# A change to a kernel

A Trainium2 kernel in raw Bass. Each change is traced through the code before it is run; then its result is given, and at the end why.

## The inputs

From the reference program:

~~~python
kernel_name = 'mk_prb_d1_jaxref_r8_eb7d6d'
~~~

The reference program's inputs, by name, type and shape:

~~~text
L0_attn_x: float32 [4, 1024, 128]
L0_attn_norm_g: float32 [128]
L0_attn_norm_b: float32 [128]
L0_attn_qw: float32 [128, 128]
L0_attn_kw: float32 [128, 128]
L0_attn_vw: float32 [128, 128]
L0_attn_ow: float32 [128, 128]
L0_attn_ob: float32 [128]
L0_attn_ffn_norm_g: float32 [128]
L0_attn_ffn_norm_b: float32 [128]
L0_attn_w1: float32 [256, 128]
L0_attn_b1: float32 [256]
L0_attn_w2: float32 [128, 256]
L0_attn_b2: float32 [128]
L0_ffn_wqkv: float32 [2, 128, 1536]
L0_ffn_q_scale: float32 [2, 64]
L0_ffn_k_scale: float32 [2, 64]
L0_ffn_wo: float32 [2, 512, 128]
L0_ffn_ln_g: float32 [2, 128]
L0_ffn_ln_b: float32 [2, 128]
L0_ffn_w1: float32 [2, 128, 682]
L0_ffn_b1: float32 [2, 682]
L0_ffn_w2: float32 [2, 341, 128]
L0_ffn_b2: float32 [2, 128]
~~~

## The kernel

This version passes the check below. Parts that the changes do not touch are left out, as marked.

~~~python
from contextlib import ExitStack
import concourse.bass as bass
import numpy as np
from concourse import mybir
F32 = mybir.dt.float32
BF16 = mybir.dt.bfloat16
ALU = mybir.AluOpType
ACT = mybir.ActivationFunctionType
AX = mybir.AxisListType
P = 128
NB = 4
T = 1024
NT = T // P
D = 128
RH, RD = 16, 8
BL = 32
NBL = P // BL
NG = 4
DEPTH = 2
H, DH = 8, 64
INNER = H * DH
WIN = 64
HID = int(D * 4 * 2 / 3)
CHUNKS = [(0, 128), (128, 128), (256, HID - 256)]
NC = len(CHUNKS)
EPS = 1e-5
MASKED = -1e30
C_ID, C_GRP, C_GQ, C_GK, C_BD, C_VM, C_CAUSAL = 0, 128, 256, 384, 512, 640, 768
C_HM = C_CAUSAL + BL
C_GM, C_SD = C_HM + NG, C_HM + 2 * NG
C_END = C_SD + 1
# ... lines 32 to 62 left out
    before = (i[:WIN, None] <= i[None, :WIN])
# ... lines 64 to 71 left out
def need(eng, sem, value):
    if isinstance(value, int) and value <= 0:
        return
    eng.wait_ge(sem, value)
def program(nc, a, out):
    with ExitStack() as ctx:
        def sb(name, shape, dt=F32):
            return ctx.enter_context(nc.sbuf_tensor(name, shape, dt))
        def sem(name):
            return ctx.enter_context(nc.semaphore(name))
# ... lines 82 to 106 left out
        COLS = {"ng": 0, "nb": 1, "ob": 2, "fg": 3, "fb": 4, "b1a": 5, "b2a": 7,
                "lg": 8, "lb": 10, "b2": 12}
        def c(name, k=0):
            return col[:, COLS[name] + k:COLS[name] + k + 1]
        aT = sb("aT", [P, 8, P])
        x = sb("x", [P, NB, NT, D])
        x1T = x[:, :, :, :].rearrange("p b t d -> p b (t d)")
        xnT = sb("xnT", [P, NB, 1 + T])
        x2T = sb("x2T", [P, NB, 1 + T])
        bst = sb("bst", [P, NB, 6])
        mv = sb("mv", [P, NT, NB, 2])
# ... lines 118 to 126 left out
        gsh = [sb(f"gsh{k}", [P, NB]) for k in range(2)]
        hT = sb("hT", [P, NB, P])
        sq = sb("sq", [P, 2 * INNER])
        ss = sb("ss", [P, 2, 2 * H])
# ... lines 131 to 144 left out
        oT = sb("oT", [P, 4, P])
        xr = sb("xr", [P, NB, 1 + P])
        lmv = sb("lmv", [P, NB, 2])
        lbst = sb("lbst", [P, NB, 6])
        lvar = sb("lvar", [P, NB])
        lrs = sb("lrs", [P, NB])
        hn = sb("hn", [P, NB, D])
        hs = hn
        hnT = sb("hnT", [P, NB * P])
        gg = sb("gg", [P, 2, NB * P])
# ... lines 155 to 169 left out
        before = m1[:, 1, :].rearrange("p (u c n) -> p u c n", u=2, c=NBL)
        ayT = m2[:, 1, 0:NB * P]
        afh = xa4[:, :, :, :, :].rearrange("p s c g n -> p s (c g n)")
        att = state
        fin = aqk[:, :, :, :].rearrange("p u g n -> p (u g) n")
        xs = sb("xs", [P, NB, D])
        osb = aqkT[:, :, :, :].rearrange("p u g n -> p (u g) n")
        pQK = ctx.enter_context(nc.psum_tensor("pQK", [P, 1024], F32))
        pV = ctx.enter_context(nc.psum_tensor("pV", [P, 512], F32))
        pT = ctx.enter_context(nc.psum_tensor("pT", [P, 1024], F32))
        pS = ctx.enter_context(nc.psum_tensor("pS", [P, 1024], F32))
        pM = ctx.enter_context(nc.psum_tensor("pM", [P, 512], F32))
        x_ld = [sem(f"x_ld{b}") for b in range(NB)]
        cst_ld, tab_ld, aw_ld, w_ld, gain_ld, col_ld = (
            sem(n) for n in ("cst_ld", "tab_ld", "aw_ld", "w_ld", "gain_ld", "col_ld"))
        memset_done, mask_done = sem("memset_done"), sem("mask_done")
        xst_done, agg_done, st_done, var_done, rstd_done, xn_done, xnt_mm, xnt_ev, cs_done = (
            sem(n) for n in ("xst_done", "agg_done", "st_done", "var_done", "rstd_done", "xn_done", "xnt_mm", "xnt_ev", "cs_done"))
        awt_mm, awt_ev, be_mm, be_done, w1g_done, rope_done = (
            sem(n) for n in ("awt_mm", "awt_ev", "be_mm", "be_done", "w1g_done", "rope_done"))
        gn = [{n: sem(f"gn{k}_{n}") for n in ("agg", "dve", "mm", "var", "rs", "done")} for k in range(2)]
        LS = {n: sem(n) for n in (
            "carried", "v_kept", "h_low", "h_high", "qk_mm", "v_mm", "sq_done", "ss_done", "mul_done", "max_ss", "rn_done", "add_done",
            "qkn_done", "t_mm", "t_ev", "v_ev", "s_mm", "mx_done", "sub_done", "exp_done",
            "pt_mm", "pt_ev", "o_mm", "rec_done", "o_done", "ot_mm", "ot_ev", "wo_mm", "xr_carried", "xr_done", "hs",
            "ln_mm", "ln_bst", "ln_st", "ln_eps", "ln_rs", "hn_done", "hnt_mm", "hnt_ev", "ag_mm", "gelu_done",
            "hf_done", "w2_mm", "x2_done")}
        A = {n: sem(f"a_{n}") for n in (
            "xa", "xa4", "qkv_mm", "sqq", "v", "floor", "rs", "qk", "t_mm", "t_ev", "vx_mm", "vx", "kx", "qx", "st_mm", "sm",
            "kv_mm", "kvm", "before", "y_mm", "yt", "state", "ow_mm", "x1", "cs")}
        G = {n: sem(f"g_{n}") for n in ("xa", "w1_mm", "silu", "w2_mm", "att", "fin", "fin_mm", "xs", "osb", "out")}
        x_steps = a["L0_attn_x"].rearrange("b (t p) d -> t p b d", p=P)
        out_steps = out.rearrange("b (t p) d -> t p b d", p=P)
        block = ctx.enter_context(nc.Block())
        def need_apart(eng, sem, value):
            if isinstance(value, int):
                return need(eng, sem, value)
            register = eng.to_reg(value)
            eng.wait_ge(cst_ld, 32)
            eng.wait_ge(sem, register)
        def step_count(step):
            return NT * step[0] + step[1]
        def count(step, b):
            return NB * step_count(step) + b
        def is_first(step):
            return isinstance(step[1], int) and step[1] == 0
        def is_start(step):
            return step[0] == 0 and is_first(step)
        def at(new, old, k):
            step = new if k >= 0 else old
            return (step, k % NB, count(step, k % NB)) if step else None
        def run_bodies(eng, body, between):
            body((0, 0), None, None)
            body((0, 1), (0, 0), None)
            with eng.Fori(2, NT) as t:
                body((0, t), (0, t - 1), (0, t - 2))
            body((1, 0), (0, NT - 1), (0, NT - 2))
            between()
            body((1, 1), (1, 0), (0, NT - 1))
            with eng.Fori(2, NT) as t:
                body((1, t), (1, t - 1), (1, t - 2))
            body(None, (1, NT - 1), (1, NT - 2))
            body(None, None, (1, NT - 1))
        @block.sync
        def _(sp):
            for b in range(NB):
                sp.dma_start(x[:, b, :, :], a["L0_attn_x"][b].rearrange("(t p) d -> p t d", p=P)).then_inc(x_ld[b], 16)
            sp.dma_start(tab[:, :, :, :], a["k_tab"]).then_inc(tab_ld, 16)
            for l in range(DEPTH):
                sp.dma_start(wqkv[:, l, :], a["L0_ffn_wqkv"][l]).then_inc(w_ld, 16)
                sp.dma_start(wo[:, l, :, :], a["L0_ffn_wo"][l].rearrange("(c p) d -> p c d", p=P)).then_inc(w_ld, 16)
                sp.dma_start(w1[:, l, :], a["L0_ffn_w1"][l]).then_inc(w_ld, 16)
                sp.dma_start(w2[:, l, 0:2, :], a["L0_ffn_w2"][l, 0:2 * P, :].rearrange("(c p) d -> p c d", p=P)).then_inc(w_ld, 16)
                sp.dma_start(w2[0:CHUNKS[2][1], l, 2, :], a["L0_ffn_w2"][l, 2 * P:HID, :]).then_inc(w_ld, 16)
            sp.dma_start(xs[:, :, :], x_steps[0]).then_inc(G["xs"], 16)
            sp.wait_ge(G["osb"], 1)
            sp.dma_start(out_steps[0], osb[:, :, :]).then_inc(G["out"], 16)
            with sp.Fori(1, NT) as t:
                sp.wait_ge(G["out"], 16 * t)
                sp.dma_start(xs[:, :, :], x_steps[t]).then_inc(G["xs"], 16)
                sp.wait_ge(G["osb"], t + 1)
                sp.dma_start(out_steps[t], osb[:, :, :]).then_inc(G["out"], 16)
            sp.wait_ge(G["out"], 16 * NT)
        def pool_slot(eng, new, old, k):
            S = LS
            if new:
                l, t = new
                n = count(new, k)
                src = xnT if l == 0 else x2T
                if k == 0:
                    if l == 1:
                        need_apart(eng, S["x2_done"], t + 1)
                    pool_shift(eng, new, src, 0)
                if k < NB - 1:
                    pool_shift(eng, new, src, k + 1)
                need_apart(eng, S["ss_done"], n + 1)
                eng.tensor_scalar(rn[:, k % 2, :], ss[:, k % 2, :], 1e-24, None, ALU.max).then_inc(S["max_ss"], 1)
                eng.wait_ge(S["max_ss"], n + 1)
                eng.tensor_tensor(rn[:, k % 2, :], rn[:, k % 2, :], half_neg[:, 0:2 * H], ALU.pow).then_inc(S["rn_done"], 1)
            if k == NB - 1 and new and new[0] == 0:
                pool_retention_norm(eng, new[1], 0)
            if old and k == NB - 1:
                ct = step_count(old)
                need_apart(eng, S["ln_st"], NB * ct + NB)
                eng.tensor_scalar(lvar[:, :], lmv[:, :, 1], EPS, None, ALU.add).then_inc(S["ln_eps"], 1)
                eng.wait_ge(S["ln_eps"], ct + 1)
                eng.tensor_tensor(lrs[:, :], lvar[:, :], half_neg[:, 0:NB], ALU.pow).then_inc(S["ln_rs"], 1)
            if new:
                eng.wait_ge(S["mul_done"], 2 * n + 2)
                eng.tensor_tensor(m1[:, k % 2, :], m1[:, k % 2, :], m2[:, k % 2, :], ALU.add).then_inc(S["add_done"], 1)
                eng.wait_ge(S["add_done"], n + 1)
                eng.wait_ge(S["rn_done"], n + 1)
                need(eng, S["t_mm"], n - 1)
                eng.tensor_tensor(qkn[:, k % 2, :].rearrange("p (h d) -> p h d", d=DH),
                                  m1[:, k % 2, :].rearrange("p (h d) -> p h d", d=DH),
                                  rn[:, k % 2, :].unsqueeze(2).broadcast_to([P, 2 * H, DH]),
                                  ALU.mult).then_inc(S["qkn_done"], 1)
            if old and k == 0 and not is_start(old):
                need_apart(eng, S["hs"], 2 * step_count(old))
                if is_first(old):
                    eng.memset(xr[:, :, 0:1], 0.0).then_inc(S["xr_carried"], 1)
                else:
                    eng.tensor_copy(xr[:, :, 0:1], xr[:, :, P:P + 1]).then_inc(S["xr_carried"], 1)
        def pool_shift(eng, step, src, b):
            need_apart(eng, LS["qk_mm"], count(step, b) - 3)
            eng.tensor_copy(hT[0:64, b, :], src[0:64, b, bass.ds(step[1] * P + 1, P)]).then_inc(LS["h_low"], 1)
        def pool_retention_norm(eng, t, b):
            n = 4 * t + b
            need_apart(eng, A["sqq"], 2 * n + 2)
            eng.tensor_scalar(ars[:, b % 2, :], ass[:, b % 2, :], 1e-24, None, ALU.max).then_inc(A["floor"], 1)
            eng.wait_ge(A["floor"], n + 1)
            eng.tensor_tensor(ars[:, b % 2, :], ars[:, b % 2, :], half_neg[:, 0:2], ALU.pow).then_inc(A["rs"], 1)
        def pool_retention(eng, t):
            for b in range(NB):
                pool_mask_qk(eng, t, b)
                if b < NB - 1:
                    pool_retention_norm(eng, t, b + 1)
        def pool_mask_qk(eng, t, b):
            n = 4 * t + b
            shape = [P, NBL, NG, BL]
            eng.wait_ge(A["t_ev"], n + 1)
            need(eng, A["st_mm"], n - 1)
            eng.tensor_tensor(kx[:, b % 2, :, :, :],
                              aqkT[:, b % 2, 1, :].rearrange("p (c n) -> p c n", c=NBL).unsqueeze(2).broadcast_to(shape),
                              place_mask.unsqueeze(1).unsqueeze(3).broadcast_to(shape), ALU.mult).then_inc(A["kx"], 1)
            need(eng, A["y_mm"], n - 1)
            eng.tensor_tensor(qx[:, b % 2, :, :, :],
                              aqkT[:, b % 2, 0, :].rearrange("p (c n) -> p c n", c=NBL).unsqueeze(2).broadcast_to(shape),
                              group_mask.unsqueeze(1).unsqueeze(3).broadcast_to(shape), ALU.mult).then_inc(A["qx"], 1)
        def pool_group_norm(eng, k):
            g = gn[k]
            eng.wait_ge(g["var"], 1)
            eng.tensor_tensor(grs[:, :], gtmp[:, 0, :], half_neg[:, 0:NB], ALU.pow).then_inc(g["rs"], 1)
        @block.gpsimd
        def _(eng):
            eng.memset(half_neg[:, :], -0.5).then_inc(memset_done, 1)
            eng.memset(state[:, :, :], 0.0).then_inc(memset_done, 1)
            eng.memset(xnT[:, :, 0:1], 0.0).then_inc(memset_done, 1)
            eng.memset(x2T[:, :, 0:1], 0.0).then_inc(memset_done, 1)
            for b in range(NB):
                eng.memset(kT[b][:, :, P:P + WIN], 0.0).then_inc(memset_done, 1)
                eng.memset(vmix[b][:, :, 0:DH], 0.0).then_inc(memset_done, 1)
                eng.memset(vown[b][:, :, DH:DH + 1], 1.0).then_inc(memset_done, 1)
                eng.memset(vmix[b][:, :, DH:DH + 1], 1.0).then_inc(memset_done, 1)
            eng.memset(xr[:, :, 0:1], 0.0).then_inc(memset_done, 1)
            eng.wait_ge(memset_done, 5 + 4 * NB)
            eng.wait_ge(st_done, NT)
# ... lines 337 to 340 left out
            eng.wait_ge(tab_ld, 16)
            eng.wait_ge(gain_ld, 16 * 4)
            for l in range(DEPTH):
                for g in range(2):
                    eng.tensor_tensor(rope[l][:, :, g, :], tab[:, :, g, :],
                                      gain[:, l, g, :].unsqueeze(1).broadcast_to([P, NT, DH]),
                                      ALU.mult).then_inc(rope_done, 1)
                    for s in range(2):
                        eng.tensor_tensor(rope[l][:, :, 2 + g, 32 * s:32 * s + 32], tab[:, :, 2 + g, 32 * s:32 * s + 32],
                                          gain[:, l, g, 32 - 32 * s:64 - 32 * s].unsqueeze(1).broadcast_to([P, NT, 32]),
                                          ALU.mult).then_inc(rope_done, 1)
            pool_group_norm(eng, 0)
            def body(new, old, ff):
                for k in range(NB):
                    pool_slot(eng, new, old, k)
                if new and new[0] == 0:
                    pool_retention(eng, new[1])
            run_bodies(eng, body, lambda: pool_group_norm(eng, 1))
        def act_shift(eng, step, b):
            src = xnT if step[0] == 0 else x2T
            need(eng, LS["qk_mm"], count(step, b) - 3)
            eng.activation(hT[64:P, b, :], src[64:P, b, bass.ds(step[1] * P, P)], ACT.Copy).then_inc(LS["h_high"], 1)
        def act_slot(eng, new, old, ff, k):
            S = LS
            if new:
                n = count(new, k)
                if k == 0:
                    if new[0] == 1:
                        eng.wait_ge(S["x2_done"], new[1] + 1)
                    act_shift(eng, new, 0)
                if k < NB - 1:
                    act_shift(eng, new, k + 1)
                if not is_start(new):
                    need(eng, S["o_mm"], n - 3)
                    eng.activation(vmix[k][64:P, :, 0:DH], vown[k][64:P, :, 0:DH], ACT.Copy).then_inc(S["v_kept"], 1)
                    eng.activation(kT[k][:, :, P:P + WIN], kT[k][:, :, WIN:P], ACT.Copy).then_inc(S["carried"], 1)
            turned = at(new, old, k - 2)
            if turned:
                step, b, m = turned
                eng.wait_ge(S["t_mm"], m + 1)
                eng.activation(qT[:, :, :], pT[:, 0:512].rearrange("p (c n) -> p c n", c=4), ACT.Copy).then_inc(S["t_ev"], 1)
                if not is_start(step):
                    eng.wait_ge(S["carried"], m - 3)
                eng.activation(kT[b][:, :, 0:P], pT[:, 512:1024].rearrange("p (c n) -> p c n", c=4), ACT.Copy).then_inc(S["t_ev"], 1)
            if new:
                eng.wait_ge(S["v_mm"], n + 1)
                if not is_start(new):
                    eng.wait_ge(S["v_kept"], n - 3)
                values = pV[:, :].rearrange("p (h d) -> p h d", h=H)
                eng.activation(vown[k][:, :, 0:DH], values, ACT.Copy).then_inc(S["v_ev"], 1)
                eng.activation(vmix[k][0:64, :, 0:DH], values[0:64], ACT.Copy).then_inc(S["v_ev"], 1)
            if k > 0:
                act_output(eng, old, k)
            if ff and ff[0] == 1 and k == 1:
                act_block_ffn(eng, ff[1])
            if ff and k == 0:
                eng.wait_ge(S["hnt_mm"], step_count(ff) + 1)
                eng.activation(hnT[:, :], pM[:, :], ACT.Copy).then_inc(S["hnt_ev"], 1)
            weighted = at(new, old, k - 3)
            if weighted:
                eng.wait_ge(S["pt_mm"], weighted[2] + 1)
                eng.activation(prT[:, :, :], pT[:, :].rearrange("p (h n) -> p h n", h=H), ACT.Copy).then_inc(S["pt_ev"], 1)
            if k == 0:
                if turned:
                    act_exp(eng, b, m)
                if ff:
                    act_gelu(eng, ff)
            if new:
                eng.wait_ge(S["qk_mm"], n + 1)
                need(eng, S["ss_done"], n)
                eng.activation(sq[:, :], pQK[:, :], ACT.Square).then_inc(S["sq_done"], 1)
            if k == 0:
                act_output(eng, old, 0)
            elif turned:
                act_exp(eng, b, m)
            if k == NB - 1 and new and new[0] == 0:
                act_retention_project(eng, new[1], 0)
            if old and k == NB - 1:
                eng.wait_ge(S["xr_done"], count(old, NB - 1) + 1)
                need(eng, S["hnt_mm"], step_count(old))
                eng.activation(hs[0:64, :, :], xr[0:64, :, 1:1 + P], ACT.Copy).then_inc(S["hs"], 1)
                eng.activation(hs[64:P, :, :], xr[64:P, :, 0:P], ACT.Copy).then_inc(S["hs"], 1)
        def act_exp(eng, b, n):
            eng.wait_ge(LS["sub_done"], n + 1)
            eng.activation(pr[:, b % 2, :, :], pr[:, b % 2, :, :], ACT.Exp).then_inc(LS["exp_done"], 1)
        def act_output(eng, step, b):
            if step:
                eng.wait_ge(LS["ot_mm"], count(step, b) + 1)
                eng.activation(oT[:, :, :], pM[:, :].rearrange("p (c n) -> p c n", c=4), ACT.Copy).then_inc(LS["ot_ev"], 1)
        def act_gelu(eng, step):
            S, l, ct = LS, step[0], step_count(step)
            for k, (lo, m) in enumerate(CHUNKS):
                eng.wait_ge(S["ag_mm"], NC * ct + k + 1)
                if k >= 2:
                    eng.wait_ge(S["hf_done"], NC * ct + k - 1)
                pag = pQK if k % 2 == 0 else pT
                eng.activation(gg[0:m, k % 2, :], pag[0:m, 512:1024], ACT.Gelu,
                               bias=b1e[0:m, l, 1, k:k + 1]).then_inc(S["gelu_done"], 1)
        def act_retention_project(eng, t, b):
# ... lines 440 to 443 left out
            eng.activation(xa4[:, b % 2, :, :, :],
                           xa[:, b, :].rearrange("p (c n) -> p c n", c=NBL).unsqueeze(2).broadcast_to(
                               [P, NBL, NG, BL]), ACT.Copy).then_inc(A["xa4"], 1)
            eng.wait_ge(A["qkv_mm"], n + 1)
            need(eng, A["rs"], n - 1)
# ... lines 449 to 452 left out
            need(eng, A["kv_mm"], n - 1)
            eng.activation(av[:, b % 2, :], pV[:, 2 * P:3 * P], ACT.Copy).then_inc(A["v"], 1)
        def act_retention(eng, t):
            for k in range(NB + 1):
                if k < NB:
# ... lines 458 to 460 left out
                    eng.activation(aqkT[:, k % 2, :, :], pS[:, 0:256].rearrange("p (g n) -> p g n", g=2),
                                   ACT.Copy).then_inc(A["t_ev"], 1)
                if k + 1 < NB:
                    act_retention_project(eng, t, k + 1)
                if k > 0:
                    b = k - 1
                    eng.wait_ge(A["y_mm"], 4 * t + b + 1)
                    for g in range(NG):
                        r = slice(BL * g, BL * g + BL)
                        eng.activation(ayT[r, b * P:(b + 1) * P].rearrange("p (c n) -> p c n", c=NBL),
                                       pT[r, 512:1024].rearrange("p (c g n) -> p c g n", c=NBL, g=NG)[:, :, g, :],
                                       ACT.Copy).then_inc(A["yt"], 1)
        def act_block_ffn(eng, t):
            for j in range(2):
                eng.wait_ge(G["w1_mm"], 2 * t + j + 1)
                eng.activation(afh[:, j, :], pQK[:, j * 512:(j + 1) * 512], ACT.Silu, bias=c("b1a", j)).then_inc(G["silu"], 1)
        @block.scalar
        def _(eng):
# ... lines 479 to 484 left out
            def column(name, ap, k=1):
                with nc.allow_non_contiguous_dma(reason="one value per partition"):
                    eng.dma_start(col[:, COLS[name]:COLS[name] + k], ap).then_inc(col_ld, 16)
# ... lines 488 to 502 left out
            for g in range(2):
                eng.wait_ge(awt_mm, g + 1)
                eng.activation(aT[:, 4 * g:4 * g + 4, :], pT[:, 512 * g:512 * g + 512].rearrange("p (k n) -> p k n", k=4),
                               ACT.Copy).then_inc(awt_ev, 1)
            eng.wait_ge(memset_done, 3)
            with eng.Fori(0, NT) as t:
                eng.wait_ge(xnt_mm, t + 1)
                eng.activation(xnT[:, :, bass.ds(t * P + 1, P)], pM[:, :].rearrange("p (b n) -> p b n", b=NB),
                               ACT.Copy).then_inc(xnt_ev, 1)
            eng.wait_ge(memset_done, 5 + 4 * NB)
            eng.wait_ge(be_done, 2)
            eng.wait_ge(col_ld, 16 * 18)
            def body(new, old, ff):
                for k in range(NB):
                    act_slot(eng, new, old, ff, k)
                if new and new[0] == 0:
                    act_retention(eng, new[1])
            run_bodies(eng, body, lambda: None)
        def dve_rotate(eng, step, k, weighted):
            S, (l, t), n = LS, step, count(step, k)
            qk = pQK[:, :].rearrange("p (g h d) -> p g h d", g=2, h=H)
            rot = pQK[:, :].rearrange("p (g h s d) -> p g h s d", g=2, h=H, s=2)[:, :, :, ::-1, :]
            cos = rope[l][:, t, 0:2, :].unsqueeze(2).broadcast_to([P, 2, H, DH])
            sin = rope[l][:, t, 2:4, :].rearrange("p g (s d) -> p g s d", s=2).unsqueeze(2).broadcast_to([P, 2, H, 2, 32])
            eng.wait_ge(S["sq_done"], n + 1)
            need(eng, S["max_ss"], n - 1)
            eng.tensor_reduce(ss[:, k % 2, :], sq[:, :].rearrange("p (h d) -> p h d", d=DH), AX.X,
                              ALU.add).then_inc(S["ss_done"], 1)
            need(eng, S["add_done"], n - 1)
            need(eng, S["qkn_done"], n - 1)
            eng.tensor_tensor(m1[:, k % 2, :].rearrange("p (g h d) -> p g h d", g=2, h=H), qk, cos,
                              ALU.mult).then_inc(S["mul_done"], 1)
            if weighted:
                dve_output(eng, weighted[2])
            eng.tensor_tensor(m2[:, k % 2, :].rearrange("p (g h s d) -> p g h s d", g=2, h=H, s=2), rot, sin,
                              ALU.mult).then_inc(S["mul_done"], 1)
        def dve_scores(eng, b, n):
            S = LS
            eng.wait_ge(S["s_mm"], n + 1)
            sc = pS[:, :].rearrange("p (h n) -> p h n", h=H)
            eng.tensor_reduce(mx[:, :], sc, AX.X, ALU.max).then_inc(S["mx_done"], 1)
            eng.wait_ge(S["mx_done"], n + 1)
            eng.tensor_tensor(pr[:, b % 2, :, :], sc, mx[:, :].unsqueeze(2).broadcast_to([P, H, P]),
                              ALU.subtract).then_inc(S["sub_done"], 1)
        def dve_output(eng, n):
            S = LS
            po = pS[:, :].rearrange("p (g z) -> p g z", g=2)[:, :, 0:4 * (DH + 1)].rearrange("p g (h d) -> p g h d", h=4)
            eng.wait_ge(S["o_mm"], n + 1)
            eng.reciprocal(rec[:, :, :], po[:, :, :, DH]).then_inc(S["rec_done"], 1)
            eng.wait_ge(S["rec_done"], n + 1)
            eng.tensor_tensor(o[:, :].rearrange("p (c g d) -> p g c d", g=2, d=DH), po[:, :, :, 0:DH],
                              rec[:, :, :].unsqueeze(3).broadcast_to([P, 2, 4, DH]), ALU.mult).then_inc(S["o_done"], 1)
        def dve_residual(eng, step, b):
            S, (l, t), n = LS, step, count(step, b)
            src = xnT if l == 0 else x2T
            eng.wait_ge(S["wo_mm"], n + 1)
            if not is_start(step):
                eng.wait_ge(S["xr_carried"], step_count(step))
            eng.tensor_tensor(xr[:, b, 1:1 + P], pM[:, 0:P], src[:, b, bass.ds(t * P + 1, P)],
                              ALU.add).then_inc(S["xr_done"], 1)
        def dve_slot(eng, new, old, ff, k):
            retain = k == NB - 1 and new and new[0] == 0
            if retain:
                dve_retention_in(eng, new[1])
            turned = at(new, old, k - 2)
            if turned:
                dve_scores(eng, turned[1], turned[2])
            if ff and k == 0:
                dve_ln_apply(eng, ff)
                dve_ffn(eng, ff)
            weighted = at(new, old, k - 3)
            if new:
                dve_rotate(eng, new, k, weighted)
            elif weighted:
                dve_output(eng, weighted[2])
            if old:
                dve_residual(eng, old, k)
            if ff and ff[0] == 1:
                (dve_block_in, dve_block_out, dve_final, lambda *_: None)[k](eng, ff[1])
            if retain:
                dve_retention_qk(eng, new[1], 0)
            if old and k == NB - 1:
                dve_ln(eng, old)
        def dve_ln(eng, step):
            S, ct = LS, step_count(step)
            eng.wait_ge(S["ln_mm"], ct + 1)
            for b in range(NB):
                eng.bn_stats(lbst[:, b, :], pM[:, b * D:(b + 1) * D]).then_inc(S["ln_bst"], 1)
            need_apart(eng, S["ln_bst"], NB * ct + NB)
            for b in range(NB):
                eng.bn_aggr(lmv[:, b, :], lbst[:, b, :]).then_inc(S["ln_st"], 1)
        def dve_ln_apply(eng, step):
            S, ct = LS, step_count(step)
            eng.wait_ge(S["ln_rs"], ct + 1)
            for b in range(NB):
                eng.tensor_scalar(hn[:, b, :], pM[:, b * D:(b + 1) * D], lmv[:, b, 0:1], lrs[:, b:b + 1],
                                  ALU.subtract, ALU.mult).then_inc(S["hn_done"], 1)
        def dve_ffn(eng, step):
            S, (l, t), ct = LS, step, step_count(step)
            for k, (lo, m) in enumerate(CHUNKS):
                pag = pQK if k % 2 == 0 else pT
                eng.wait_ge(S["gelu_done"], NC * ct + k + 1)
                eng.scalar_tensor_tensor(out=hf[0:m, k, :], in0=pag[0:m, 0:512], scalar=b1e[0:m, l, 0, k:k + 1],
                                         in1=gg[0:m, k % 2, :], op0=ALU.add, op1=ALU.mult).then_inc(S["hf_done"], 1)
            eng.wait_ge(S["w2_mm"], ct + 1)
            dst = x2T[:, :, bass.ds(t * P + 1, P)] if l == 0 else fin[:, :, :]
            eng.scalar_tensor_tensor(out=dst, in0=pM[:, :].rearrange("p (b n) -> p b n", b=NB), scalar=c("b2", l),
                                     in1=xr[:, :, 1:1 + P], op0=ALU.add, op1=ALU.add).then_inc(S["x2_done"], 1)
        def dve_retention_in(eng, t):
            need(eng, A["qkv_mm"], 4 * t)
            for b in range(NB):
                eng.tensor_scalar(xa[:, b, :], xnT[:, b, bass.ds(t * P + 1, P)], gsc[0][:, b:b + 1], gsh[0][:, b:b + 1],
                                  ALU.mult, ALU.add).then_inc(A["xa"], 1)
        def dve_retention_qk(eng, t, b):
            n = 4 * t + b
            eng.wait_ge(A["rs"], n + 1)
            eng.wait_ge(A["v"], n + 1)
            need(eng, A["kv_mm"], n - 1)
            for g, dec in enumerate((decay_q, decay_k)):
                eng.scalar_tensor_tensor(out=aqk[:, b % 2, g, :], in0=pV[:, g * P:(g + 1) * P],
                                         scalar=ars[:, b % 2, g:g + 1], in1=dec, op0=ALU.mult,
                                         op1=ALU.mult).then_inc(A["qk"], 1)
        def dve_retention(eng, t):
# ... lines 626 to 655 left out
            eng.wait_ge(A["ow_mm"], t + 1)
            eng.scalar_tensor_tensor(out=x1T[:, :, bass.ds(t * P, P)], in0=pS[:, 512:1024].rearrange("p (b n) -> p b n", b=NB),
                                     scalar=c("ob"), in1=xnT[:, :, bass.ds(t * P + 1, P)], op0=ALU.add,
                                     op1=ALU.add).then_inc(A["x1"], 1)
            eng.wait_ge(A["x1"], t + 1)
            for b in range(NB):
                eng.bn_stats(cbst[1][:, b, t, :], x1T[:, b, bass.ds(t * P, P)]).then_inc(A["cs"], 1)
        def dve_block_in(eng, t):
            for b in range(NB):
                eng.tensor_scalar(xa[:, b, :], x1T[:, b, bass.ds(t * P, P)], gsc[1][:, b:b + 1], gsh[1][:, b:b + 1],
                                  ALU.mult, ALU.add).then_inc(G["xa"], 1)
        def dve_block_out(eng, t):
            eng.wait_ge(G["w2_mm"], t + 1)
            eng.scalar_tensor_tensor(out=att[:, :, :], in0=pM[:, :].rearrange("p (b n) -> p b n", b=NB), scalar=c("b2a"),
                                     in1=x1T[:, :, bass.ds(t * P, P)], op0=ALU.add, op1=ALU.add).then_inc(G["att"], 1)
            eng.wait_ge(LS["x2_done"], NT + t + 1)
            eng.wait_ge(G["att"], t + 1)
            eng.tensor_tensor(fin[:, :, :], fin[:, :, :], att[:, :, :], ALU.add).then_inc(G["fin"], 1)
        def dve_final(eng, t):
            eng.wait_ge(G["fin_mm"], t + 1)
            eng.wait_ge(G["xs"], 16 * t + 16)
            eng.tensor_tensor(osb[:, :, :], pM[:, :].rearrange("p (b d) -> p b d", b=NB), xs[:, :, :],
                              ALU.add).then_inc(G["osb"], 1)
        def dve_group_norm(eng, k, gain_col, bias_col):
# ... lines 680 to 684 left out
            def then(ins):
                steps[0] += 1
                ins.then_inc(g["dve"], 1)
                eng.wait_ge(g["dve"], steps[0])
            then(eng.tensor_copy(cst2[:, 0, :], cmv[:, :, 0]))
            then(eng.tensor_tensor(cst2[:, 1, :], cmv[:, :, 0], cmv[:, :, 0], ALU.mult))
# ... lines 691 to 702 left out
        def _(eng):
# ... lines 704 to 716 left out
            def normalize(half):
                for u in range(2):
                    t = 2 * half + u
                    need(eng, xnt_mm, 2 * half)
                    for b in range(NB):
                        eng.tensor_scalar(xn[:, u, b, :], x[:, b, t, :], mv[:, t, b, 0:1], rstd[:, t, b:b + 1],
                                          ALU.subtract, ALU.mult).then_inc(xn_done, 1)
# ... lines 724 to 726 left out
            with eng.Fori(0, NT) as t:
                eng.wait_ge(xnt_ev, t + 1)
                for b in range(NB):
                    eng.bn_stats(cbst[0][:, b, t, :], xnT[:, b, bass.ds(t * P + 1, P)]).then_inc(cs_done, 1)
            eng.wait_ge(cs_done, NB * NT)
            eng.wait_ge(w_ld, 16 * 5 * DEPTH)
# ... lines 733 to 742 left out
            def body(new, old, ff):
                for k in range(NB):
                    dve_slot(eng, new, old, ff, k)
                if new and new[0] == 0:
                    dve_retention(eng, new[1])
            def between():
                eng.wait_ge(A["cs"], NB * NT)
                dve_group_norm(eng, 1, c("fg"), c("fb"))
            run_bodies(eng, body, between)
        def pe_turn(eng, b, n):
            S = LS
            eng.wait_ge(S["qkn_done"], n + 1)
            need(eng, S["t_ev"], 2 * n)
            need(eng, S["pt_ev"], n - 1)
            for j in range(8):
                mm = eng.transpose(pT[:, j * P:(j + 1) * P], qkn[:, b % 2, j * P:(j + 1) * P], ident)
            mm.then_inc(S["t_mm"], 1)
        def pe_scores(eng, step, b, n):
            S = LS
# ... lines 762 to 764 left out
            if b == 2:
                eng.wait_ge(A["x1"], step[1] + 1 if step[0] == 0 else NT)
            mask = mask16[:, 0 if is_first(step) else 1, :].unsqueeze(1).broadcast_to([P, 4, P])
            for g in range(2):
                eng.matmul(pS[:, g * 512:(g + 1) * 512], mask16[:, 2, :], mask, start=True, stop=False,
                           skip_group_check=True)
            kk = kT[b]
            for j in range(4):
                for g in range(2):
                    r = slice(64 * g, 64 * g + 64)
                    col0 = g * 512 + j * P
                    for w in range(2):
                        if w == 0:
                            for s, lo in enumerate((0, P)):
                                mm = eng.matmul(pS[0:64, col0 + 64 * s:col0 + 64 * s + 64], qT[r, j, 0:64],
                                                kk[r, j, lo:lo + 64], start=False, stop=True, skip_group_check=True)
                        else:
                            mm = eng.matmul(pS[64:P, col0:col0 + P], qT[r, j, 64:P], kk[r, j, 0:P],
                                            start=False, stop=True, skip_group_check=True)
            mm.then_inc(S["s_mm"], 1)
        def pe_turn_weights(eng, b, n, turned):
            S = LS
            eng.wait_ge(S["exp_done"], n + 1)
            need(eng, S["pt_ev"], n)
            if turned:
                eng.wait_ge(S["t_ev"], 2 * (n + 2))
            for j in range(8):
                mm = eng.transpose(pT[:, j * P:(j + 1) * P], pr[:, b % 2, j, :], ident)
            mm.then_inc(S["pt_mm"], 1)
        def pe_values(eng, b, n, turned):
            S = LS
# ... lines 796 to 800 left out
            for i in range(H):
                g, j = i // 4, i % 4
                for w in range(2):
                    col0 = g * 512 + j * (DH + 1)
                    mm = eng.matmul(pS[64 * w:64 * w + 64, col0:col0 + DH + 1], prT[:, i, 64 * w:64 * w + 64],
                                    (vown if w else vmix)[b][:, 2 * j + g, :], start=(j == 0), stop=True,
                                    skip_group_check=True)
            mm.then_inc(S["o_mm"], 1)
        def pe_turn_output(eng, n):
            S = LS
            eng.wait_ge(S["o_done"], n + 1)
            need(eng, S["xr_done"], n)
            for j in range(4):
                mm = eng.transpose(pM[:, j * P:(j + 1) * P], o[:, j * P:(j + 1) * P], ident)
            mm.then_inc(S["ot_mm"], 1)
        def pe_wo(eng, l, n):
            eng.wait_ge(LS["ot_ev"], n + 1)
            for j in range(4):
                mm = eng.matmul(pM[:, 0:P], wo[:, l, j, :], oT[:, j, :], start=(j == 0), stop=(j == 3))
            mm.then_inc(LS["wo_mm"], 1)
        def pe_slot(eng, new, old, ff, k):
            S = LS
            block_ffn = ff and ff[0] == 1
            turned = at(new, old, k - 2)
            weighted = at(new, old, k - 3)
            if turned:
                pe_turn(eng, turned[1], turned[2])
            if new:
                l, n = new[0], count(new, k)
                eng.wait_ge(S["h_low"], n + 1)
                eng.wait_ge(S["h_high"], n + 1)
                need(eng, S["v_ev"], 2 * n)
                eng.matmul(pV[:, :], hT[:, k, :], wqkv[:, l, 1024:1536], start=True, stop=True).then_inc(S["v_mm"], 1)
            if k > 0 and old:
                if k == 2 and block_ffn:
                    eng.wait_ge(G["att"], ff[1] + 1)
                if k == 3 and block_ffn:
                    eng.wait_ge(G["osb"], ff[1] + 1)
                pe_turn_output(eng, count(old, k))
            if k == 1 and block_ffn:
                need(eng, S["mul_done"], 2 * n if new else 0)
                eng.wait_ge(G["xa"], 4 * ff[1] + 4)
                for j in range(2):
                    eng.matmul(pQK[:, j * 512:(j + 1) * 512], aT[:, 4 + j, :], xa[:, :, :], start=True,
                               stop=True).then_inc(G["w1_mm"], 1)
            if turned:
                pe_scores(eng, *turned)
            if k == 0 and ff:
                ct = step_count(ff)
                eng.wait_ge(S["hn_done"], NB * ct + NB)
                for b in range(NB):
                    mm = eng.transpose(pM[:, b * P:(b + 1) * P], hn[:, b, :], ident)
# ... lines 853 to 857 left out
            if new:
                need(eng, S["mul_done"], 2 * n)
                if k == 1 and block_ffn:
                    eng.wait_ge(G["silu"], 2 * ff[1] + 2)
                for g in range(2):
                    mm = eng.matmul(pQK[:, g * 512:(g + 1) * 512], hT[:, k, :], wqkv[:, l, g * 512:(g + 1) * 512],
                                    start=True, stop=True)
                mm.then_inc(S["qk_mm"], 1)
            if k == 0 and old:
                if ff:
                    eng.wait_ge(S["x2_done"], step_count(ff) + 1)
                pe_turn_output(eng, count(old, 0))
            if k > 0 and old:
                pe_wo(eng, old[0], count(old, k))
            if k == NB - 1 and new and new[0] == 0:
                pe_retention_project(eng, new[1], 0)
            if weighted:
                pe_values(eng, weighted[1], weighted[2], turned)
            if k == 0 and old:
                pe_wo(eng, old[0], count(old, 0))
            if k == 1 and block_ffn:
                eng.wait_ge(G["silu"], 2 * ff[1] + 2)
                if old:
                    eng.wait_ge(S["xr_done"], count(old, 1) + 1)
                for j in range(2):
                    mm = eng.matmul(pM[:, :], aT[:, 6 + j, :], afh[:, j, :], start=(j == 0), stop=(j == 1))
                mm.then_inc(G["w2_mm"], 1)
            if k == 2 and block_ffn:
                eng.wait_ge(G["fin"], ff[1] + 1)
                if old:
                    eng.wait_ge(S["xr_done"], count(old, 2) + 1)
                for b in range(NB):
                    mm = eng.transpose(pM[:, b * P:(b + 1) * P], fin[:, b, :], ident)
                mm.then_inc(G["fin_mm"], 1)
            if k == NB - 1 and old:
                eng.wait_ge(S["hs"], 2 * step_count(old) + 2)
                for b in range(NB):
                    mm = eng.transpose(pM[:, b * P:(b + 1) * P], hs[:, b, :], ident)
                mm.then_inc(S["ln_mm"], 1)
        def pe_ffn(eng, step, weighted):
            S, l, ct = LS, step[0], step_count(step)
            eng.wait_ge(S["hnt_ev"], ct + 1)
            last = isinstance(step[1], int) and ct == DEPTH * NT - 1
            eng.wait_ge(S["mul_done"], 2 * NB * (ct + (1 if last else 2)))
            if weighted:
                eng.wait_ge(S["pt_ev"], weighted[2] + 1)
            for k, (lo, m) in enumerate(CHUNKS):
                pag = pQK if k % 2 == 0 else pT
                if k == 2:
                    eng.wait_ge(S["hf_done"], NC * ct + 1)
# ... lines 908 to 915 left out
        def pe_retention_project(eng, t, b):
            n = 4 * t + b
            if b == 0:
                eng.wait_ge(A["xa"], 4 * t + 4)
                eng.wait_ge(LS["v_ev"], 2 * (4 * t + 4))
            need(eng, A["qk"], 2 * n)
            eng.matmul(pV[:, 0:3 * P], xa[:, b, :], aT[:, 0:3, :], start=True, stop=True).then_inc(A["qkv_mm"], 1)
        def pe_retention(eng, t):
            eng.wait_ge(LS["pt_ev"], 4 * t + 1)
            eng.wait_ge(LS["o_done"], 4 * t + 1)
            for k in range(NB + 1):
# ... lines 927 to 935 left out
                if k < NB:
# ... lines 937 to 942 left out
                    if k == 0:
                        eng.wait_ge(LS["mul_done"], 8 * t + 8)
                    need(eng, A["kvm"], n)
                    for c_ in range(NBL):
                        rows = slice(0, (c_ + 1) * BL)
                        mm = eng.matmul(pQK[:, 512 + c_ * P:512 + (c_ + 1) * P], aqk[rows, k % 2, 1, :], av[rows, k % 2, :],
                                        start=True, stop=True)
                    mm.then_inc(A["kv_mm"], 1)
                if k > 0:
# ... lines 952 to 956 left out
                    for c_ in range(NBL):
                        cols = slice(512 + c_ * P, 512 + (c_ + 1) * P)
                        eng.matmul(pT[:, cols], vx[:, b % 2, c_, :], sm[:, b % 2, c_, :, :], start=True, stop=False)
                        mm = eng.matmul(pT[:, cols], before[:, b % 2, c_ - 1, :] if c_ else state[:, b, :],
                                        qx[:, b % 2, c_, :, :], start=False, stop=True)
                    mm.then_inc(A["y_mm"], 1)
# ... lines 963 to 973 left out
        def pe_group_norm(eng, k):
            eng.wait_ge(gn[k]["dve"], 3)
            eng.matmul(pV[:, 0:2 * NB], group_avg, cst2[:, :, :], start=True, stop=True).then_inc(gn[k]["mm"], 1)
        @block.tensor
        def _(eng):
# ... lines 979 to 984 left out
            def transpose_normalized(half):
                for u in range(2):
                    t = 2 * half + u
                    eng.wait_ge(xn_done, 4 * t + 4)
                    need(eng, xnt_ev, t)
                    for b in range(NB):
                        mm = eng.transpose(pM[:, b * P:(b + 1) * P], xn[:, u, b, :], ident)
                    mm.then_inc(xnt_mm, 1)
# ... lines 993 to 999 left out
                    for k, (lo, m) in enumerate(CHUNKS):
                        at = 64 + (l * 2 + s) * NC + k
                        mm = eng.matmul(pV[0:m, at:at + 1], w1[:, l, s * HID + lo:s * HID + lo + m], c("lb", l),
                                        start=True, stop=True)
            mm.then_inc(be_mm, 1)
            eng.wait_ge(be_done, 2)
            pe_group_norm(eng, 0)
            eng.wait_ge(gn[0]["done"], 1)
            eng.wait_ge(w1g_done, DEPTH)
            eng.wait_ge(awt_ev, 2)
            eng.wait_ge(xnt_ev, NT)
            eng.wait_ge(mask_done, 1)
            eng.wait_ge(memset_done, 5 + 4 * NB)
            def body(new, old, ff):
                for k in range(NB):
                    pe_slot(eng, new, old, ff, k)
                if new and new[0] == 0:
                    pe_retention(eng, new[1])
            def between():
                eng.wait_ge(LS["v_ev"], 2 * (4 * NT + 4))
                pe_group_norm(eng, 1)
            run_bodies(eng, body, between)
_INS = ["L0_attn_x", "L0_attn_norm_g", "L0_attn_norm_b", "L0_attn_qw", "L0_attn_kw", "L0_attn_vw", "L0_attn_ow",
        "L0_attn_ob", "L0_attn_ffn_norm_g", "L0_attn_ffn_norm_b", "L0_attn_w1", "L0_attn_b1", "L0_attn_w2",
        "L0_attn_b2", "L0_ffn_wqkv", "L0_ffn_q_scale", "L0_ffn_k_scale", "L0_ffn_wo", "L0_ffn_ln_g", "L0_ffn_ln_b",
        "L0_ffn_w1", "L0_ffn_b1", "L0_ffn_w2", "L0_ffn_b2"]
def kernel(**inputs):
    import concourse.bacc as _bacc
    from concourse.bass_utils import run_bass_kernel_spmd as _run
    nc = _bacc.Bacc("TRN2", target_bir_lowering=False, num_devices=1)
    cst, tab, mask = constants()
    arrays = {"k_cst": cst, "k_tab": tab, "k_mask": mask}
    arrays.update({n: np.ascontiguousarray(inputs[n]) for n in _INS})
    aps = {n: nc.dram_tensor("in_" + n, v.shape, mybir.dt.from_np(v.dtype), kind="ExternalInput").ap()
           for n, v in arrays.items()}
    out = nc.dram_tensor("out_0", (NB, T, D), F32, kind="ExternalOutput").ap()
    program(nc, aps, out)
    r = _run(nc, [{"in_" + n: v for n, v in arrays.items()}], core_ids=[0])
    return r.results[0]["out_0"]
~~~

## The check

Each version is built for the chip and then run in the instruction-level simulator with its race detector on. The run must end, and the outputs must be finite and agree with the reference within bounds. A version can fail by a data race, a semaphore race, a deadlock, NaN or inf, wrong values, a read of memory that it has not written, or a refusal by the build. The simulator fills memory that was never written with NaN and refuses most reads of bytes that still belong to an earlier tile.

## Change 1, to the kernel above

~~~diff
--- before.py
+++ after.py
@@ -189,7 +189,7 @@
             sem(n) for n in ("awt_mm", "awt_ev", "be_mm", "be_done", "w1g_done", "rope_done"))
         gn = [{n: sem(f"gn{k}_{n}") for n in ("agg", "dve", "mm", "var", "rs", "done")} for k in range(2)]
         LS = {n: sem(n) for n in (
-            "carried", "v_kept", "h_low", "h_high", "qk_mm", "v_mm", "sq_done", "ss_done", "mul_done", "max_ss", "rn_done", "add_done",
+            "carried", "v_kept", "h_ready", "qk_mm", "v_mm", "sq_done", "ss_done", "mul_done", "max_ss", "rn_done", "add_done",
             "qkn_done", "t_mm", "t_ev", "v_ev", "s_mm", "mx_done", "sub_done", "exp_done",
             "pt_mm", "pt_ev", "o_mm", "rec_done", "o_done", "ot_mm", "ot_ev", "wo_mm", "xr_carried", "xr_done", "hs",
             "ln_mm", "ln_bst", "ln_st", "ln_eps", "ln_rs", "hn_done", "hnt_mm", "hnt_ev", "ag_mm", "gelu_done",
@@ -252,16 +252,14 @@
             sp.wait_ge(G["out"], 16 * NT)
         def pool_slot(eng, new, old, k):
             S = LS
+            if old and k == 0 and not is_start(old):
+                need_apart(eng, S["hs"], 2 * step_count(old))
+                if is_first(old):
+                    eng.memset(xr[:, :, 0:1], 0.0).then_inc(S["xr_carried"], 1)
+                else:
+                    eng.tensor_copy(xr[:, :, 0:1], xr[:, :, P:P + 1]).then_inc(S["xr_carried"], 1)
             if new:
-                l, t = new
                 n = count(new, k)
-                src = xnT if l == 0 else x2T
-                if k == 0:
-                    if l == 1:
-                        need_apart(eng, S["x2_done"], t + 1)
-                    pool_shift(eng, new, src, 0)
-                if k < NB - 1:
-                    pool_shift(eng, new, src, k + 1)
                 need_apart(eng, S["ss_done"], n + 1)
                 eng.tensor_scalar(rn[:, k % 2, :], ss[:, k % 2, :], 1e-24, None, ALU.max).then_inc(S["max_ss"], 1)
                 eng.wait_ge(S["max_ss"], n + 1)
@@ -284,15 +282,6 @@
                                   m1[:, k % 2, :].rearrange("p (h d) -> p h d", d=DH),
                                   rn[:, k % 2, :].unsqueeze(2).broadcast_to([P, 2 * H, DH]),
                                   ALU.mult).then_inc(S["qkn_done"], 1)
-            if old and k == 0 and not is_start(old):
-                need_apart(eng, S["hs"], 2 * step_count(old))
-                if is_first(old):
-                    eng.memset(xr[:, :, 0:1], 0.0).then_inc(S["xr_carried"], 1)
-                else:
-                    eng.tensor_copy(xr[:, :, 0:1], xr[:, :, P:P + 1]).then_inc(S["xr_carried"], 1)
-        def pool_shift(eng, step, src, b):
-            need_apart(eng, LS["qk_mm"], count(step, b) - 3)
-            eng.tensor_copy(hT[0:64, b, :], src[0:64, b, bass.ds(step[1] * P + 1, P)]).then_inc(LS["h_low"], 1)
         def pool_retention_norm(eng, t, b):
             n = 4 * t + b
             need_apart(eng, A["sqq"], 2 * n + 2)
@@ -359,7 +348,9 @@
         def act_shift(eng, step, b):
             src = xnT if step[0] == 0 else x2T
             need(eng, LS["qk_mm"], count(step, b) - 3)
-            eng.activation(hT[64:P, b, :], src[64:P, b, bass.ds(step[1] * P, P)], ACT.Copy).then_inc(LS["h_high"], 1)
+            for rows, back in ((slice(0, 64), 0), (slice(64, P), 1)):
+                eng.activation(hT[rows, b, :], src[rows, b, bass.ds(step[1] * P + 1 - back, P)],
+                               ACT.Copy).then_inc(LS["h_ready"], 1)
         def act_slot(eng, new, old, ff, k):
             S = LS
             if new:
@@ -565,18 +556,21 @@
             if retain:
                 dve_retention_in(eng, new[1])
             turned = at(new, old, k - 2)
+            if ff and k == 0:
+                dve_ln_apply(eng, ff)
             if turned:
                 dve_scores(eng, turned[1], turned[2])
             if ff and k == 0:
-                dve_ln_apply(eng, ff)
                 dve_ffn(eng, ff)
+            if k > 0 and old:
+                dve_residual(eng, old, k)
             weighted = at(new, old, k - 3)
             if new:
                 dve_rotate(eng, new, k, weighted)
             elif weighted:
                 dve_output(eng, weighted[2])
-            if old:
-                dve_residual(eng, old, k)
+            if k == 0 and old:
+                dve_residual(eng, old, 0)
             if ff and ff[0] == 1:
                 (dve_block_in, dve_block_out, dve_final, lambda *_: None)[k](eng, ff[1])
             if retain:
@@ -827,8 +821,7 @@
                 pe_turn(eng, turned[1], turned[2])
             if new:
                 l, n = new[0], count(new, k)
-                eng.wait_ge(S["h_low"], n + 1)
-                eng.wait_ge(S["h_high"], n + 1)
+                eng.wait_ge(S["h_ready"], 2 * n + 2)
                 need(eng, S["v_ev"], 2 * n)
                 eng.matmul(pV[:, :], hT[:, k, :], wqkv[:, l, 1024:1536], start=True, stop=True).then_inc(S["v_mm"], 1)
             if k > 0 and old:
@@ -1018,6 +1011,7 @@
             def between():
                 eng.wait_ge(LS["v_ev"], 2 * (4 * NT + 4))
                 pe_group_norm(eng, 1)
+                eng.wait_ge(gn[1]["dve"], 4)
             run_bodies(eng, body, between)
 _INS = ["L0_attn_x", "L0_attn_norm_g", "L0_attn_norm_b", "L0_attn_qw", "L0_attn_kw", "L0_attn_vw", "L0_attn_ow",
         "L0_attn_ob", "L0_attn_ffn_norm_g", "L0_attn_ffn_norm_b", "L0_attn_w1", "L0_attn_b1", "L0_attn_w2",
~~~

### Trace

1. Diff, in order.
 - Semaphores `h_low` and `h_high` become one, `h_ready`.
 - In `pool_slot` the `xr` carry (column 0 of `xr`, `xr_carried`) moves to the front; the `hT[0:64]` shifts and the `x2_done` wait go.
 - `pool_shift` is deleted.
 - `act_shift` copies both halves of `hT[:, b, :]` and increments `h_ready` twice.
 - `dve_slot`: `dve_ln_apply` moves before `dve_scores`; `dve_residual` for k > 0 moves before `dve_rotate`.
 - `pe_slot` waits `h_ready >= 2 * n + 2`.
 - `between` on the tensor queue adds `eng.wait_ge(gn[1]["dve"], 4)`.

2. Shift indices. Low rows: `step[1] * P + 1 - 0`, the same columns that Pool read. High rows: `+ 1 - 1`, column t*128, as before. At t=0 low reads 1..128 and high reads 0..127; at t=7 low reads 897..1024 of 1025. Both row slices start at 0 and 64 and are SBUF, legal for ScalarE. Values are unchanged.

3. Count of `h_ready`. Each (step, b) gives two increments, in order 0,1,2,3 per step: slot 0 shifts b=0 and 1, slot 1 shifts 2, slot 2 shifts 3. For n=0 the wait is 2, for n=5 it is 12, for n=63 it is 128. All increments come from ScalarE, whose queue is strict FIFO, so 2n+2 cannot be met by a later pair. Neither old name remains in the printed code.

4. Does ScalarE have the source data? Layer 1 keeps `eng.wait_ge(S["x2_done"], new[1] + 1)`; (0,t) raises `x2_done` to t+1 and writes columns t*P+1..t*P+128, exactly the low range. Layer 0 reads `xnT`, written by ScalarE itself; the prologue then waits `be_done` and `col_ld`. The highest high-half read already touched tile 7's columns 897..1023, so the low half adds only column 1024 of that same instruction. The overwrite of `hT[:, b]` waits `qk_mm >= n - 3`, which is completion of item n-4; its V matmul was issued earlier and matmuls complete in order.

5. Does the earlier Pool carry deadlock? It waits `hs >= 2 * step_count(old)`. Pool's previous slot 3 already waited for `ln_st` of the step before `old`; that needs `ln_mm`, and PE issues it after `hs >= 2*ct + 2`, the same number. The condition already holds. For old=(0,1): `hs >= 2`. `xr[:, :, P:P+1]` is rewritten only after DVE's `xr_carried` wait of 1. For old=(1,0) the memset branch makes count 8, matching `step_count`=8.

6. `dve_ln_apply` before `dve_scores`. It needs `ln_rs` of ff, raised by Pool in the previous body's slot 3, with nothing from this body. It reads `pM`; PE's first write of `pM` in slot 0 follows its `hn_done` wait. Was anyone using `hn_done` as proof that `pS` had been read? `pe_values` in slot 0 writes `pS`; its waits are left out. In body ((0,1),(0,0),None) there is no ff and no `hn_done`, yet it has the same hazard, so the passing code needs a guard of its own there.

7. Residual before rotate, k > 0: is there a cycle? Slot k, old k: `wo_mm` needs `ot_ev`, `ot_mm`, `o_done(old,k)`. `dve_output` in slot k-1 handles at(k-1-3), which is old k, so it is already done. `pe_turn_output` also needs `xr_done >= count(old,k)`: residual k-1, done. PE issues `pe_wo` after the slot's QK matmul, which needs `mul_done >= 2n`, the previous rotate. ScalarE's `act_output` precedes the Square, and its earlier waits on PE (`t_mm`, `v_mm`, `o_mm`, `qk_mm >= n-2`) come from PE work before it. At k=1 with block FFN, PE waits `silu` before QK; `act_block_ffn` follows only `act_output` and needs `w1_mm`, whose `xa` comes from DVE slot 0. No edge needs this slot's rotate.

8. Slot 0: PE issues `pe_wo(old,0)` after `pe_values`, and old 0's output was computed in the prior slot 3. The diff keeps residual 0 after rotate, as before. In the tail body (new None), slot 1 uses old 1, output in slot 0; slot 3 has no weighted item. It closes. All residual writes of `xr` still follow `dve_ffn`'s read in slot 0.

9. Orders lost when `xr_done` no longer implies the rotate. `pQK` overwrites wait `mul_done` explicitly. `pS`: in slots 1 to 3 `pe_turn_output` waits `o_done(old,k)` ahead of `pe_scores`. In slot 0 of a layer-1 body, `pe_scores` overwrites what `dve_output` of prior slot 3 reads; formerly `ln_mm`'s `hs` wait implied that. Lines 762 to 764 are left out, so whether `o_done` is waited there is not visible. In layer 0 `pe_retention` waits `o_done >= 4t+1`. This remains a residual risk.

10. Orders lost with Pool's shift. PE's `h_low` wait used to come behind Pool's `rope` build and `pool_group_norm`. DVE reads `rope`; `rope_done` has no printed waiter, so any waiter lies in left-out lines such as 733 to 742. For the second group norm: PE writes `pV[:, 0:8]`, DVE reads it, and the next `v_mm` in body (1,1) overwrites `pV`. Pool's wait on `var` formerly held that back. The new wait on `dve` at 4 replaces it: `pe_group_norm` waits 3 before the matmul, so increment 4 is the first DVE step after those three. The `then` helper waits each step. Lines 691 to 702 are left out, so it is not visible that this step is the sole reader of `pV`.

11. Can that wait hang? DVE's group norm follows `A["cs"] >= 32`, complete in layer 0, and the matmul has been issued. `var` and `rs` with Pool add no PE dependency. PE therefore waits only on work that proceeds.

12. Weighing. Counts, slices and queue orders close on printed lines. The riskiest new access is body (1,1)'s V matmul over `pV`, closed by `eng.wait_ge(gn[1]["dve"], 4)` as far as can be seen. Less visible are the `pS` write in slot 0 of layer 1 and the `rope` read; an unordered `pS` write would show as a data race. The forecast is a pass.

Verdict before the run: it passes the check (chance of passing: 79 in 100).

### Result

The version passed the check.

## Why change 1 passed

A near version failed with a data race:

~~~text
PsumBankConflict: PSUM bank conflict (core 0): DVE READ(pV) and the earlier PE WRITE(pV) both use PSUM bank 2, partitions 0-31, and nothing orders them: the earlier instruction is PE instruction #3242 and engine DVE is only synchronized with PE instructions through #3233.
Prior Instruction I-5064 :  PE Matmult wait:S[v_ev]>=72 out=[dt.float32@pV_set:[[512, 128], [1, 512]]] in=[dt.float32@wqkv_set+2560:[[3072, 128], [1, 512]], dt.float32@hT_set:[[512, 128], [1, 128]]] start_tensor_calc=True stop_tensor_calc=True tile_size=(128, 128) tile_position=(0, 0)  update:S[v_mm]++1
[cut]
~~~

From that version to this one:

~~~diff
--- before.py
+++ after.py
@@ -1012,4 +1012,5 @@
                 eng.wait_ge(LS["v_ev"], 2 * (4 * NT + 4))
                 pe_group_norm(eng, 1)
+                eng.wait_ge(gn[1]["dve"], 4)
             run_bodies(eng, body, between)
 _INS = ["L0_attn_x", "L0_attn_norm_g", "L0_attn_norm_b", "L0_attn_qw", "L0_attn_kw", "L0_attn_vw", "L0_attn_ow",
~~~

The easiest place to break was bank `pV` around the second group norm. `pe_group_norm(eng, 1)` writes `pV[:, 0:2 * NB]` and DVE reads it back. In body (1,1), slot 0, n = 36, PE then overwrites all of `pV` with the V matmul.

Before the change that matmul waited on `h_low`. Pool raised it for this item only after `pool_group_norm(eng, 1)` had passed `eng.wait_ge(g["var"], 1)`. With both shifts on ScalarE, whose `between` is `lambda: None`, `h_ready` can reach 74 while DVE is still in the group norm. The `v_ev` wait, 2 * 36 = 72, is already met by PE's own wait in `between`.

The near version's message shows this: the prior instruction is `PE Matmult wait:S[v_ev]>=72`, writing `pV` and updating `v_mm`, unordered with `DVE READ(pV)`. The one differing line, `eng.wait_ge(gn[1]["dve"], 4)`, holds PE until DVE's first step after the three that precede the matmul. That this step covers the `pV` read is likely; those lines are left out.

The deciding rule is in the message, and the Trainium skill's PSUM page states it too: two engines on one bank and quadrant must be ordered. On a chip the near version risks `PSUM_COLLISION` (not run).

The trace in hindsight. Step 10 decided it: it named the lost Pool order through `var`, the V matmul of body (1,1), and the wait at 4. The near version's message confirms that pair. 

Steps 9 and 10 left three doubts on unprinted lines: the `pS` overwrite in slot 0 of layer 1, the `rope` read, and whether increment 4 covers the `pV` read. The race detector reported none of them in this run; which lines order them stays unseen.

Step 6 left `pe_values` in slot 0 to unseen lines. Where ff exists, a printed line already closes it: PE waits `eng.wait_ge(S["x2_done"], step_count(ff) + 1)` before `pe_values`, and DVE raises that after `dve_scores`.

To carry over. When a producer's work moves to another engine, list what its old queue waited for before it signalled, such as Pool's `var` wait, and check that each reuse of a PSUM bank which relied on that detour still has an explicit wait.
